# A change to a kernel

A Trainium2 kernel in raw Bass. Each change is traced through the code before it is run; then its result is given, and at the end why.

## The inputs

From the reference program:

~~~python
kernel_name = 'mk_xattn_ffn_d1_seqx_r8_f024b9'
~~~

The reference program's inputs, by name, type and shape:

~~~text
x: float32 [8, 256, 256]
ctx_512: float32 [8, 64, 64]
L0_xattn_Wq: float32 [256, 256]
L0_xattn_Wkv_expand: float32 [512, 64]
L0_xattn_Wout: float32 [256, 256]
L0_ffn_w1: float32 [1024, 256]
L0_ffn_g1: float32 [256]
L0_ffn_w2: float32 [1024, 256]
L0_ffn_g2: float32 [256]
L0_ffn_w3: float32 [256, 1024]
L0_ffn_g3: float32 [1024]
~~~

## The kernel

This version passes the check below. Parts that the changes do not touch are left out, as marked.

~~~python
import concourse.bass as bass
from concourse import mybir
from contextlib import ExitStack
fp32 = mybir.dt.float32
bf16 = mybir.dt.bfloat16
i16 = mybir.dt.int16
ALU = mybir.AluOpType
ACT = mybir.ActivationFunctionType
AX = mybir.AxisListType
P = 128
ROUND = 1.5 * 2.0 ** 23
INT_BIAS = 0x4080
MASKED = -3.0e38
CLIP = 1e-4
def need(engine, semaphore, value):
    if isinstance(value, int) and value <= 0:
        return
    engine.wait_ge(semaphore, value)
def build_program(nc, x_d, ctx_d, wq_d, wkv_d, wout_d, w1_d, g1_d, w2_d, g2_d, w3_d, g3_d, out_d):
    B, S, D = x_d.shape
    SK, L = ctx_d.shape[1:]
    H = w1_d.shape[0]
    NH = 16
    HD = D // NH
    TB = S // P
    DC = D // P
    HC = H // P
    HPC = NH // DC
    PR = HPC // 2
    BD = TB * D
    NT = B * TB
    WN = H * D // P
    BLK = WN // P
    stack = ExitStack()
    with stack:
        def sb(name, shape, dt=fp32):
            return stack.enter_context(nc.sbuf_tensor(name, shape, dt))
        def bank(name, columns=512):
            return stack.enter_context(nc.psum_tensor(name, [P, columns], fp32))
        def sem(name):
            return stack.enter_context(nc.semaphore(name))
        x_sb = sb("x_sb", [P, NT * D])
        wq_in = sb("wq_in", [P, DC, D])
        wout_in = sb("wout_in", [P, DC, D])
        wkv_in = sb("wkv_in", [P, 2 * DC, L])
        ctx_in = sb("ctx_in", [P, B * SK // P, L])
        w_in = sb("w_in", [P, 3 * WN])
        g12 = sb("g12", [P, 2, D])
# ... lines 49 to 55 left out
        wqT = sb("wqT", [P, DC, D])
        woutT = sb("woutT", [P, DC, D])
        wkvT = sb("wkvT", [L, 2 * D])
        ctxT = sb("ctxT", [L, B, 2, SK])
        kT = sb("kT", [P, DC, B * SK])
# ... lines 61 to 75 stand in the diff
        probs = sb("probs", [P, TB, NH * SK])
        half_sum = sb("half_sum", [P, TB, NH, SK // 2])
        row_sum = sb("row_sum", [P, TB, NH])
        recip = sb("recip", [P, TB, NH])
        recip_w = sb("recip_w", [P, TB, D])
        probsT = sb("probsT", [P, 2 * PR, S])
        recipT = sb("recipT", [P, DC, S])
        attnT = sb("attnT", [P, DC, S])
# ... lines 84 to 94 left out
        bank4, bank5, bank6, bank7 = bank("bank4"), bank("bank5"), bank("bank6"), bank("bank7")
        halves = (bank6, bank7)
        down_banks, hT_banks = (bank4, bank7), (bank5, bank6)
        x0_in, x12_in, x_in, wq_ld, ctx_ld, wkv_ld, wout_ld, g_ld = map(sem, (
            "x0_in", "x12_in", "x_in", "wq_ld", "ctx_ld", "wkv_ld", "wout_ld", "g_ld"))
        w_ld = [sem(f"w{i}_ld") for i in (1, 2, 3)]
        ones_set, const_set, ident_set, cast_set = map(sem, (
            "ones_set", "const_set", "ident_set", "cast_set"))
        wqT_done, ctxT_done, wkvT_done, kT_done, v_done, woutT_done = map(sem, (
# ... lines 104 to 111 stand in the diff
            "scores_done", "max_ready", "shifted", "probs_ready", "sums_ready", "recip_ready"))
        recip_wide, kp0_ready, half_ready = sem("recip_wide"), sem("kp0_ready"), sem("half_ready")
        pT_done, pT_ready, pv_done, rT_done, rT_ready, attnT_ready = map(sem, (
            "pT_done", "pT_ready", "pv_done", "rT_done", "rT_ready", "attnT_ready"))
        wo_done, bank4_free = sem("wo_done"), sem("bank4_free")
        abs_done, wsum_done, ws_step, inv_ready, ln_in, ln_out, ath_ready = map(sem, (
            "abs_done", "wsum_done", "ws_step", "inv_ready", "ln_in", "ln_out", "ath_ready"))
        tanh_ready, tern_ready, wT_done, wT_ready = map(sem, (
# ... lines 120 to 123 left out
        def late(b):
            return isinstance(b, int) and AHEAD <= b < B
        def live(b):
            return not isinstance(b, int) or b < B
        xc = sb("xc", [P, TB, D])
        u = sb("u", [P, TB, 2, D])
# ... lines 130 to 132 left out
        fb_ve = sb("fb_ve", [P, TB])
# ... lines 134 to 136 left out
        fb_a = sb("fb_a", [P, TB])
# ... lines 138 to 141 left out
        dq_x = sb("dq_x", [P, B * TB * 2])
        root_x = sb("root_x", [P, B * TB * 2])
        round_c = sb("round_c", [P, 2])
        q_x = sb("q_x", [P, TB, 2, D])
        xqT = sb("xqT", [P, B * TB, 2 * DC, P], bf16)
# ... lines 147 to 154 left out
        bound_x = sb("bound_x", [P, B * TB * 2])
# ... lines 156 to 162 left out
        y = sb("y", [P, 2, D])
        b_bn, b_stats, xc_ready, u_ready, b_ve, b_a, u_max_ready = map(sem, (
            "b_bn", "b_stats", "xc_ready", "u_ready", "b_ve", "b_a", "u_max_ready"))
        um_scaled, mx_ready, m_kept, rmx_ready, qsx_ready, dqx_ready, rootx_ready, boundx_ready = map(sem, (
            "um_scaled", "mx_ready", "m_kept", "rmx_ready", "qsx_ready", "dqx_ready", "rootx_ready", "boundx_ready"))
        qx_ready, xT_done, xqT_ready = map(sem, ("qx_ready", "xT_done", "xqT_ready"))
        up1_done, up2_done, gate_ready, hh_ready, sq_ready, c_ready, cm_ready = map(sem, (
            "up1_done", "up2_done", "gate_ready", "hh_ready", "sq_ready", "c_ready", "cm_ready"))
        bound_ready, w_down_ready, ms_ready, r_ready, mh_ready, rmh_ready, qsh_ready, dqh_ready = map(sem, (
            "bound_ready", "w_down_ready", "ms_ready", "r_ready", "mh_ready", "rmh_ready", "qsh_ready", "dqh_ready"))
        qh_ready, hT_done, hT_ready, down_done, y_ready = map(sem, (
            "qh_ready", "hT_done", "hT_ready", "down_done", "y_ready"))
        stored = (sem("stored_even"), sem("stored_odd"))
        last_c_ready = sem("last_c_ready")
        def low_half(ap):
            return ap.bitcast(bf16).rearrange("p (n two) -> p n two", two=2)[:, :, 0]
        def schedule(engine, slot):
            for T in range(1, 3 * TB):
                slot(T, T % TB, T // TB)
            with engine.Fori(3, B - 2) as j:
                for t in range(TB):
                    slot(TB * j + t, t, j)
            for T in range(NT - 2 * TB, NT + 3):
                slot(T, T % TB, T // TB)
        def live_tile(T):
            return not isinstance(T, int) or 0 <= T < NT
        def last_tile(T):
            return isinstance(T, int) and T == NT - 1
        def tile_cols(b, t, n=D):
            return bass.ds(b * BD + t * D, n)
        with nc.Block() as block:
            @block.sync
            def _(sp):
                def load_x(b0, n):
                    return sp.dma_start(
                        x_sb[:, b0 * BD:(b0 + n) * BD].rearrange("p (n d) -> p n d", d=D),
                        x_d[b0:b0 + n].rearrange("b (t p) d -> p (b t) d", p=P))
                load_x(0, 1).then_inc(x0_in, 16)
                sp.dma_start(ctx_in[:], ctx_d.rearrange("b s l -> (b s) l").rearrange(
# ... lines 202 to 211 stand in the diff
                sp.dma_start(g3b[:], g3_d.partition_broadcast(P)).then_inc(g_ld, 16)
                def store(T, t):
                    need(sp, y_ready, T + 1)
                    sp.dma_start(out_d.rearrange("b s d -> (b s) d")[bass.ds(T * P, P), :],
                                 y[:, t, :]).then_inc(stored[t], 16)
                with sp.Fori(0, B) as j:
                    for t in range(TB):
                        store(TB * j + t, t)
                for t in range(TB):
                    sp.wait_ge(stored[t], 16 * B)
            @block.gpsimd
            def _(pool):
                g = nc.gpsimd
                g.memset(ident[:], 1.0).then_inc(ones_set, 1)
                g.memset(mask_h[:], 0.0).then_inc(ones_set, 1)
# ... lines 227 to 233 stand in the diff
                g.memset(rms_eps[:], 1e-8)
                g.memset(round_c[:, 0:1], ROUND + INT_BIAS)
                g.memset(round_c[:, 1:2], -float(INT_BIAS))
# ... lines 237 to 240 left out
                g.affine_select(out=mask_h[:], in_=mask_h[:], compare_op=ALU.is_ge, fill=MASKED, base=0,
                                pattern=[[0, HPC], [-1, SK]], channel_multiplier=1).then_inc(const_set, 1)
                g.affine_select(out=head_of[:], in_=head_of[:], compare_op=ALU.is_ge, fill=0.0, base=0,
                                pattern=[[-HD, HPC]], channel_multiplier=1).then_inc(ones_set, 1)
                g.affine_select(out=key_half[:, 0:1], in_=key_half[:, 0:1], compare_op=ALU.is_ge, fill=0.0,
                                base=SK - 1, pattern=[[0, 1]], channel_multiplier=-1)
                g.affine_select(out=key_half[:, 1:2], in_=key_half[:, 1:2], compare_op=ALU.is_ge, fill=0.0,
                                base=-SK, pattern=[[0, 1]], channel_multiplier=1)
# ... lines 249 to 264 stand in the diff
                        last = g.tensor_tensor(
                            out=k_diag[:, c, :, :],
                            in0=kT[:, c, bass.ds(b * SK, SK)].unsqueeze(1).to_broadcast([P, HPC, SK]),
                            in1=head_of[:].unsqueeze(2).to_broadcast([P, HPC, SK]), op=ALU.mult)
                    last.then_inc(kp_ready, 1)
                def values(b):
                    need(pool, pv_done, b)
                    v = v_all[:].rearrange("p b d -> p (b d)")[:, bass.ds(b * D, D)]
                    g.tensor_tensor(
                        out=v_pair[:], in0=v.rearrange("p (n h d) -> p n h d", h=2, d=HD),
# ... lines 275 to 288 stand in the diff
                    for t in range(TB):
                        need(pool, probs_ready, 2 * b + t + 1)
                        e = probs[:, t, :].rearrange("p (n h k) -> p n h k", h=2, k=SK // 2)
                        last = g.tensor_tensor(out=half_sum[:, t, :, :], in0=e[:, :, 0, :], in1=e[:, :, 1, :],
                                               op=ALU.add)
                    last.then_inc(half_ready, 1)
                def factor(b):
                    need(pool, b_stats, b + 1)
                    g.tensor_tensor(out=fb_ve[:], in0=fb_mv[:, :, 1], in1=one_eps[:], op=ALU.mult).then_inc(b_ve, 1)
                    need(pool, b_ve, 2 * b + 1)
# ... lines 299 to 305 stand in the diff
                    for t in range(TB):
                        last = g.tensor_tensor(out=u[:, t, :, :],
                                               in0=xc[:, t, :].unsqueeze(1).to_broadcast([P, 2, D]),
                                               in1=g12[:], op=ALU.mult)
                    last.then_inc(u_ready, 1)
                def iteration(j):
                    if from_(j, 2):
# ... lines 313 to 320 stand in the diff
                        values(j + 1)
                        half_sums(j + 1)
                def gained(T, t):
                    need(pool, hh_ready, T + 1)
                    g.tensor_tensor(out=c_h[:, t, :], in0=hh[:, t, :], in1=g3b[:], op=ALU.mult).then_inc(c_ready, 1)
                def scales(T, t, b):
                    now, before = slice(t, t + 1), slice(1 - t, 2 - t)
# ... lines 328 to 330 left out
                    if live_tile(T):
                        need(pool, sq_ready, T + 1)
                        g.tensor_tensor(out=ms_h[:, now], in0=sum_sq[:, now], in1=rms_eps[:],
                                        op=ALU.add).then_inc(ms_ready, 1)
                    if live_tile(T - 1):
                        g.tensor_scalar(m_h[:, before], c_max[:, before], bound_h[:, before], 127.0, ALU.mult,
                                        ALU.max).then_inc(mh_ready, 1)
                    if live_tile(T):
                        need(pool, ms_ready, T + 1)
                        g.tensor_tensor(out=r_h[:, now], in0=ms_h[:, now], in1=neg_half[:, 0:1],
                                        op=ALU.pow).then_inc(r_ready, 1)
                    if live_tile(T - 1):
                        need(pool, mh_ready, T)
                        need(pool, y_ready, T - 2)
                        g.tensor_tensor(out=dq_h[:, before], in0=m_h[:, before], in1=w_down[:],
                                        op=ALU.mult).then_inc(dqh_ready, 1)
                    if live_tile(T):
                        need(pool, r_ready, T + 1)
                        need(pool, boundx_ready, b + 1)
                        g.tensor_tensor(out=bound_h[:, now], in0=r_h[:, now], in1=bound_x[:, bass.ds(2 * T + 1, 1)],
                                        op=ALU.mult).then_inc(bound_ready, 1)
# ... lines 352 to 359 left out
                iteration(0)
                pool.wait_ge(g_ld, 48)
                iteration(1)
                iteration(2)
                with pool.Fori(3, 5) as j:
                    iteration(j)
                iteration(5)
                iteration(6)
# ... lines 368 to 373 left out
            def _(pe):
# ... lines 375 to 377 left out
                def square_T(bank_, w):
                    for kc in range(DC):
                        for oc in range(DC):
                            last = transpose(bank_[:, (kc * DC + oc) * P:(kc * DC + oc + 1) * P],
                                             w[:, oc, kc * P:(kc + 1) * P])
                    return last
                def values_of(b):
                    for n in range(2):
                        last = nc.tensor.matmul((bank4 if b % 4 == 0 else bank7)[:, n * D:(n + 1) * D], ctxT[:, b + n, :, :],
# ... lines 387 to 397 stand in the diff
                    need(pe, rT_ready, b - 2)
                    for oc in range(DC):
                        for kc in range(DC):
                            last = nc.tensor.matmul(bank5[:, oc * S:(oc + 1) * S], wqT[:, kc, oc * P:(oc + 1) * P],
                                                    nT[:, kc, :], start=(kc == 0), stop=(kc == DC - 1))
                    last.then_inc(q_done, 1)
                def scores(b):
                    need(pe, shifted, 2 * b)
                    for c in range(DC):
# ... lines 407 to 412 left out
                    for t in range(TB):
                        for c in range(DC):
                            n = t * DC + c
# ... lines 416 to 418 left out
                def probs_T(b, t):
                    need(pe, probs_ready, 2 * b + t + 1)
                    if t == 0 and live(b + 2):
                        need(pe, nT_ready, b + 3)
                    for g in range(2):
# ... lines 424 to 427 left out
                        for i in range(PR):
                            n = g * PR + i
                            last = transpose(halves[g][:, i * P:(i + 1) * P], probs[:, t, n * P:(n + 1) * P])
                        last.then_inc(pT_done, 1)
                def weigh(b):
# ... lines 433 to 435 left out
                    for c in range(DC):
# ... lines 437 to 441 left out
                def recip_T(b):
                    need(pe, recip_wide, b + 1)
                    if live(b + 2):
                        need(pe, qT_ready, b + 3)
                    for c in range(DC):
# ... lines 447 to 449 left out
                def project(b):
                    need(pe, attnT_ready, b + 1)
                    for t in range(TB):
                        for c in range(DC):
                            last = nc.tensor.matmul(bank4[:, t * D:(t + 1) * D], attnT[:, c, t * P:(t + 1) * P],
                                                    woutT[:, c, :], start=(c == 0), stop=(c == DC - 1))
                    last.then_inc(wo_done, 1)
                def weights_T(i, half):
# ... lines 458 to 462 left out
                    for n in range(BLK // 2):
                        block = half * BLK // 2 + n
                        last = nc.tensor.matmul(bank7[:].bitcast(bf16)[:, n * P:(n + 1) * P],
# ... lines 466 to 468 left out
                def keep_warm(n):
                    for _ in range(n):
# ... lines 471 to 480 stand in the diff
                last.then_inc(ctxT_done, 1)
                pe.wait_ge(wkv_ld, 16)
                for n in range(2 * DC):
                    last = transpose(wide[0:L, n * P:(n + 1) * P], wkv_in[:, n, :])
                last.then_inc(wkvT_done, 1)
                pe.wait_ge(wqT_set, 1)
# ... lines 487 to 489 left out
                for c in range(DC):
# ... lines 491 to 497 left out
                pe.wait_ge(const_set, 3)
                scores(0)
# ... lines 500 to 505 stand in the diff
                    return nc.tensor.matmul(bank_[:].bitcast(bf16)[:, n * P:(n + 1) * P], low_half(q), ident_h[:],
                                            is_transpose=True, start=True, stop=True)
                def tokens_T(b, bank_):
                    need(pe, xqT_ready, b)
                    for t in range(TB):
                        need(pe, qx_ready, 2 * b + t + 1)
                        for w in range(2):
                            for c in range(DC):
                                last = transposed(bank_, q_x[:, t, w, c * P:(c + 1) * P], (t * 2 + w) * DC + c)
                    last.then_inc(xT_done, 1)
                def iteration(j, i=None):
                    first = isinstance(j, int) and j == 0
                    if live(j + 1):
                        scores(j + 1)
# ... lines 520 to 525 stand in the diff
                        need(pe, rT_ready, j)
                        tokens_T(j - 3, bank5)
                    if first:
                        pe.wait_ge(wout_ld, 16)
                        square_T(bank5, wout_in).then_inc(woutT_done, 1)
                    else:
                        project(j - 1)
                    probs_T(j, 1)
                    if first:
                        pe.wait_ge(woutT_set, 1)
                    if from_(j, 3):
                        need(pe, xqT_ready, j - 2)
                    if live(j + 2):
                        query(j + 2)
                    if i is not None:
                        weights_T(i, 0)
                    weigh(j)
                    recip_T(j)
                    if i is not None:
                        weights_T(i, 1)
                    if live(j + 3):
                        normT(j + 3)
                pe.wait_ge(abs_done, 3)
                nc.tensor.matmul(bank6[:, 0:3], ones[:], abs_sum[:], start=True, stop=True).then_inc(wsum_done, 1)
                for j in range(3):
                    iteration(j, j)
                pe.wait_ge(wT_ready, 6)
                with pe.Fori(3, 5) as j:
                    iteration(j)
                iteration(5)
                iteration(6)
                def xqT_cols(T, n):
                    return xqT[:].rearrange("p t n k -> p (t n k)")[:, bass.ds((T * 2 * DC + n) * P, P)]
                def up(T, t, b, w):
                    if w == 0:
                        need(pe, xqT_ready, b + 1)
                        need(pe, gate_ready, T)
                    else:
                        need(pe, hh_ready, T)
                    w_cols = wT[:, w * WN:(w + 1) * WN].rearrange("p (n c k) -> p n c k", c=DC, k=P)
                    for n in range(H // 512):
                        for c in range(DC):
                            last = nc.tensor.matmul(wide[:, (w * 2 + n) * 512:(w * 2 + n + 1) * 512],
                                                    xqT_cols(T, w * DC + c), w_cols[:, 4 * n:4 * n + 4, c, :],
                                                    start=(c == 0), stop=(c == DC - 1))
# ... lines 571 to 577 left out
                def down(T, t):
# ... lines 579 to 582 left out
                    w_cols = wT[:, 2 * WN:3 * WN].rearrange("p (o n k) -> p n o k", o=DC, k=P)
                    for n in range(HC):
                        last = nc.tensor.matmul(down_banks[t][:, 0:D], hT[:, t, n, :], w_cols[:, n, :, :],
                                                start=(n == 0), stop=(n == HC - 1))
                    last.then_inc(down_done, 1)
                def slot(T, t, b):
# ... lines 589 to 596 left out
                    if t == 0 and late(b + AHEAD - 1) and b > 0:
                        need(pe, y_ready, 2 * (b - 1))
                        tokens_T(b + AHEAD - 1, bank7)
                need(pe, shifted, 2 * B)
# ... lines 601 to 608 left out
                tokens_T(4, bank7)
                slot(0, 0, 0)
                project(7)
                tokens_T(5, bank7)
                need(pe, bank4_free, B + 1)
                schedule(pe, slot)
# ... lines 615 to 627 stand in the diff
                def query_copy(b):
                    need(act, q_done, b + 1)
                    need(act, scores_done, 2 * b)
                    a.copy(qT[:].rearrange("p c s -> p (c s)"), bank5[:]).then_inc(qT_ready, 1)
                def probs_T_copy(b, t):
                    for g in range(2):
                        need(act, pT_done, 4 * b + 2 * t + g + 1)
                        a.copy(probsT[:, g * PR:(g + 1) * PR, t * P:(t + 1) * P],
                               halves[g][:].rearrange("p (n s) -> p n s", s=P)).then_inc(pT_ready, 1)
                def recip_widen(b):
                    need(act, recip_ready, b + 1)
                    a.copy(recip_w[:].rearrange("p t (n d) -> p (t n) d", d=HD),
                           recip[:].rearrange("p t n -> p (t n)").unsqueeze(2).to_broadcast(
                               [P, TB * NH, HD])).then_inc(recip_wide, 1)
                def recip_T_copy(b):
                    need(act, rT_done, b + 1)
# ... lines 644 to 650 stand in the diff
                def weight_tanh(i):
# ... lines 652 to 665 stand in the diff
                query_copy(1)
# ... lines 667 to 675 stand in the diff
                    need(act, xT_done, b)
                    for t in range(TB):
                        for w in range(2):
                            last = a.activation(q_x[:, t, w, :], u[:, t, w, :], ACT.Identity,
                                                scale=qs_x[:, t, w:w + 1], bias=round_c[:, 0:1])
                        last.then_inc(qx_ready, 1)
                def tokens_T_copy(b, bank_):
                    need(act, xT_done, b + 1)
                    n = TB * 2 * DC * P
                    a.activation(xqT[:].rearrange("p t n k -> p (t n k)")[:, bass.ds(b * n, n)], bank_[:].bitcast(i16),
                                 ACT.Identity, bias=round_c[:, 1:2]).then_inc(xqT_ready, 1)
                def iteration(j, meanwhile=None):
                    if from_(j, 1):
                        recip_T_copy(j - 1)
                    if live(j + 2):
                        norm_T_copy(j + 2)
                    if from_(j, 3):
                        quantise(j - 3)
                    if meanwhile is not None:
                        meanwhile()
                    recip_widen(j)
                    probs_T_copy(j, 0)
                    if isinstance(j, int) and j == 0:
                        act.wait_ge(woutT_done, 1)
                        a.copy(woutT[:].rearrange("p c s -> p (c s)"), bank5[:]).then_inc(woutT_set, 1)
# ... lines 701 to 708 stand in the diff
                    if live(j + 2):
                        query_copy(j + 2)
                    if live(j + 1):
                        exponentials(j + 1, 0)
                        exponentials(j + 1, 1)
                act.wait_ge(const_set, 3)
                act.wait_ge(inv_ready, 1)
                for j in range(3):
                    iteration(j, lambda: weight_tanh(j))
                with act.Fori(3, 5) as j:
                    iteration(j)
                iteration(5)
                def silu(T, t, b):
                    need(act, up1_done, T + 1)
                    need(act, dqx_ready, b + 1)
                    a.activation(gate[:, t, :], wide[:, 0:H], ACT.Silu,
                                 scale=dq_x[:, bass.ds(2 * T, 1)]).then_inc(gate_ready, 1)
                def square(T, t, b):
                    need(act, hh_ready, T + 1)
                    need(act, rootx_ready, b + 1)
                    a.activation(sq_junk[:, t, :], hh[:, t, :], ACT.Square, scale=root_x[:, bass.ds(2 * T + 1, 1)],
                                 accum_out=sum_sq[:, t:t + 1]).then_inc(sq_ready, 1)
                def hidden_T_copy(T, t):
                    need(act, hT_done, T + 1)
                    a.activation(hT[:, t, :, :].rearrange("p n k -> p (n k)"), hT_banks[t][:].bitcast(i16), ACT.Identity,
                                 bias=round_c[:, 1:2]).then_inc(hT_ready, 1)
                def slot(T, t, b):
# ... lines 736 to 741 left out
                    if t == 1 and late(b + AHEAD - 1) and b > 0:
                        tokens_T_copy(b + AHEAD - 1, bank7)
# ... lines 744 to 761 left out
                tokens_T_copy(4, bank7)
                square(0, 0, 0)
                quantise(5)
                tokens_T_copy(5, bank7)
                schedule(act, slot)
            @block.vector
# ... lines 768 to 781 stand in the diff
                def maximum(b, t):
                    need(dve, scores_done, 2 * b + t + 1)
                    v.tensor_reduce(out=row_max[:, t, :], in_=by_head(wide, t), op=ALU.max,
                                    axis=AX.X).then_inc(max_ready, 1)
                def shift(b, t):
                    need(dve, max_ready, 2 * b + t + 1)
                    need(dve, pT_done, 4 * b - 2 + 2 * t if not isinstance(b, int) or b else 0)
                    v.tensor_tensor(probs[:, t, :].rearrange("p (n k) -> p n k", k=SK), by_head(wide, t),
                                    row_max[:, t, :].unsqueeze(2).to_broadcast([P, NH, SK]),
                                    ALU.subtract).then_inc(shifted, 1)
                def sums(b):
                    need(dve, half_ready, b + 1)
                    v.tensor_reduce(out=row_sum[:], in_=half_sum[:], op=ALU.add, axis=AX.X).then_inc(sums_ready, 1)
# ... lines 795 to 797 left out
                def divide(b):
                    need(dve, pv_done, b + 1)
                    need(dve, rT_ready, b + 1)
                    v.tensor_tensor(attnT[:].rearrange("p c s -> p (c s)"), bank4[:],
                                    recipT[:].rearrange("p c s -> p (c s)"), ALU.mult).then_inc(attnT_ready, 1)
                def residual(b):
                    need(dve, wo_done, b + 1)
                    cols = bass.ds(b * BD, BD)
                    v.tensor_tensor(x_sb[:, cols], bank4[:], x_sb[:, cols], ALU.add).then_inc(bank4_free, 1)
                def ternary(i):
                    need(dve, tanh_ready, i + 1)
                    v.tensor_scalar(w_tern[:], w_tanh[:], ROUND, ROUND, ALU.add, ALU.subtract).then_inc(tern_ready, 1)
                def weights_T_copy(i, half):
                    need(dve, wT_done, 2 * i + half + 1)
                    v.tensor_copy(wT[:, (2 * i + half) * (WN // 2):(2 * i + half + 1) * (WN // 2)],
# ... lines 813 to 829 stand in the diff
                dve.wait_ge(kT_set, 2)
                v.tensor_tensor(k_diag[:, 1, :, :], kT[:, 1, 0:SK].unsqueeze(1).to_broadcast([P, HPC, SK]),
                                head_of[:].unsqueeze(2).to_broadcast([P, HPC, SK]), ALU.mult).then_inc(kp0_ready, 1)
                def values_copy(b, n):
                    dve.wait_ge(v_done, n)
                    v.tensor_copy(v_all[:, b:b + 2, :].rearrange("p b d -> p (b d)"),
                                  (bank4 if b % 4 == 0 else bank7)[:]).then_inc(v_set, 1)
# ... lines 837 to 850 stand in the diff
                    steps[0] += 1
                    instruction.then_inc(ws_step, 1)
# ... lines 853 to 862 stand in the diff
                    need(dve, b_bn, 2 * b + 2)
                def aggregate_sum(b):
                    for t in range(TB):
                        last = v.bn_aggr(fb_mv[:, t, :], fb_bn[:, t, :])
                    last.then_inc(b_stats, 1)
                def centre(b):
                    need(dve, b_stats, b + 1)
                    for t in range(TB):
                        last = v.tensor_scalar(xc[:, t, :], x_sb[:, tile_cols(b, t)], fb_mv[:, t, 0:1], None,
                                               ALU.subtract)
# ... lines 873 to 877 left out
                def scales_1(b):
                    need(dve, b_a, b + 1)
                    need(dve, u_max_ready, b + 1)
                    v.tensor_tensor(m_x[:], u_max[:], fb_a[:].unsqueeze(2).to_broadcast([P, TB, 2]),
                                    ALU.mult).then_inc(um_scaled, 1)
# ... lines 883 to 885 left out
                def scales_3(b):
# ... lines 887 to 890 left out
                    else:
                        v.tensor_copy(m_ahead[:, bass.ds(b * 2 * TB, 2 * TB)],
                                      m_x[:].rearrange("p t w -> p (t w)")).then_inc(m_kept, 1)
                def scales_4(b):
                    need(dve, rmx_ready, b + 1)
                    need(dve, qx_ready, 2 * b)
                    v.scalar_tensor_tensor(out=qs_x[:], in0=rm_x[:], scalar=127.0,
                                           in1=fb_a[:].unsqueeze(2).to_broadcast([P, TB, 2]), op0=ALU.mult,
                                           op1=ALU.mult).then_inc(qsx_ready, 1)
                    if late(b):
                        root_scales(b, 1)
                def product_scales(b, n, m):
                    v.tensor_tensor(dq_x[:, b * 2 * TB:(b + n) * 2 * TB].rearrange("p (t w) -> p t w", w=2), m,
                                    w_ath[:, 0:2].unsqueeze(1).to_broadcast([P, n * TB, 2]),
                                    ALU.mult).then_inc(dqx_ready, n)
# ... lines 906 to 908 left out
                def root_scales(b, n):
                    cols = slice(b * 2 * TB, (b + n) * 2 * TB)
                    need(dve, dqx_ready, b + n)
                    v.tensor_scalar(root_x[:, cols], dq_x[:, cols], float(H) ** -0.5, None,
                                    ALU.mult).then_inc(rootx_ready, n)
                    v.tensor_scalar(bound_x[:, cols], dq_x[:, cols], 127 / CLIP, None,
                                    ALU.mult).then_inc(boundx_ready, n)
                def iteration(j, i=None):
                    front = from_(j, 2)
# ... lines 918 to 930 stand in the diff
                    if from_(j, 1):
                        need(dve, bank4_free, j + 1)
                    shift(j + 1, 0)
                    shift(j + 1, 1)
                    if i is not None:
                        weights_T_copy(i, 0)
                    if isinstance(j, int) and j == B - 2:
                        divide(j)
                    if from_(j, 1):
                        measure_sum(j - 1)
                    if i == 2:
                        weights_T_copy(i, 1)
                    if front:
                        token_max(j - 2)
                        scales_1(j - 2)
                    if from_(j, 1) and not front and i is None:
                        need(dve, b_bn, 2)
                    if from_(j, 1):
                        aggregate_sum(j - 1)
                    if front:
                        scales_2(j - 2)
                    if from_(j, 1):
                        centre(j - 1)
                    if front:
                        scales_3(j - 2)
                    if i is not None and i < 2:
                        weights_T_copy(i, 1)
                    if front:
                        scales_4(j - 2)
                def log_branch():
                    dve.wait_ge(ln_out, 1)
                    step(v.tensor_scalar(log, w_ln[:], 0.5, None, ALU.mult))
                    step(v.tensor_tensor(diff, poly, log, ALU.subtract))
                    step(v.tensor_tensor(diff, diff, small, ALU.mult))
                    step(v.tensor_tensor(w_ath[:], log, diff, ALU.add))
                    v.tensor_scalar(w_ath[:], w_ath[:], 1.0 / 127, None, ALU.mult).then_inc(ath_ready, 1)
                    dve.wait_ge(ath_ready, 1)
                    v.tensor_scalar(w_down[:], w_ath[:, 2:3], CLIP / 127, None, ALU.mult).then_inc(w_down_ready, 1)
                step(v.tensor_tensor(sq, w_s[:], w_s[:], ALU.mult))
                step(v.tensor_scalar(poly, sq, 1.0 / 13, None, ALU.mult))
                for n in (11, 9, 7, 5, 3):
                    step(v.scalar_tensor_tensor(out=poly, in0=poly, scalar=1.0 / n, in1=sq, op0=ALU.add, op1=ALU.mult))
                step(v.scalar_tensor_tensor(out=poly, in0=poly, scalar=1.0, in1=w_s[:], op0=ALU.add, op1=ALU.mult))
                step(v.tensor_scalar(one_minus, w_s[:], -1.0, 1.0, ALU.mult, ALU.add))
                step(v.reciprocal(one_minus, one_minus))
                step(v.tensor_scalar(small, w_s[:], 0.25, None, ALU.is_lt))
                v.scalar_tensor_tensor(out=w_ln[:], in0=w_s[:], scalar=1.0, in1=one_minus, op0=ALU.add,
                                       op1=ALU.mult).then_inc(ln_in, 1)
                iteration(0, 0)
                iteration(1, 1)
                iteration(2, 2)
                with dve.Fori(3, 5) as j:
                    iteration(j)
                iteration(5)
                log_branch()
                kept_product_scales(0, 4)
                iteration(6)
                def gated(T, t):
                    need(dve, gate_ready, T + 1)
                    need(dve, up2_done, T + 1)
                    v.tensor_tensor(hh[:, t, :], gate[:, t, :], wide[:, H:2 * H], ALU.mult).then_inc(hh_ready, 1)
                def gained(T, t):
                    need(dve, hh_ready, T + 1)
                    v.tensor_tensor(c_h[:, t, :], hh[:, t, :], g3b[:], ALU.mult).then_inc(last_c_ready, 1)
                def quantise_hidden(T, t):
                    need(dve, qsh_ready, T + 1)
                    need(dve, hT_done, T - 1)
                    v.tensor_scalar(q_h[:, t, :], c_h[:, t, :], qs_h[:, t:t + 1], ROUND + INT_BIAS, ALU.mult,
                                    ALU.add).then_inc(qh_ready, 1)
# ... lines 1000 to 1009 left out
                def hidden_scale(T, t):
                    one = slice(t, t + 1)
                    need(dve, rmh_ready, T + 1)
                    need(dve, bound_ready, T + 1)
                    v.tensor_scalar(qs_h[:, one], rm_h[:, one], 127.0, bound_h[:, one], ALU.mult, ALU.min).then_inc(qsh_ready, 1)
                def finish(T, t, b):
# ... lines 1016 to 1018 left out
                    v.scalar_tensor_tensor(out=y[:, t, :], in0=down_banks[t][:, 0:D], scalar=dq_h[:, t:t + 1],
                                           in1=x_sb[:, bass.ds(T * D, D)], op0=ALU.mult,
                                           op1=ALU.add).then_inc(y_ready, 1)
# ... lines 1022 to 1089 left out
~~~

## The check

Each version is built for the chip and then run in the instruction-level simulator with its race detector on. The run must end, and the outputs must be finite and agree with the reference within bounds. A version can fail by a data race, a semaphore race, a deadlock, NaN or inf, wrong values, a read of memory that it has not written, or a refusal by the build. The simulator fills memory that was never written with NaN and refuses most reads of bytes that still belong to an earlier tile.

## Change 1, to the kernel above

~~~diff
--- before.py
+++ after.py
@@ -61,15 +61,14 @@
         v_all = sb("v_all", [P, B, D])
         k_diag = sb("k_diag", [P, DC, HPC, SK])
         v_pair = sb("v_pair", [P, 2 * PR, 2, HD])
-        ln_bn = sb("ln_bn", [P, TB, 6])
-        ln_mv = sb("ln_mv", [P, TB, 2])
-        ln_ve = sb("ln_ve", [P, TB])
-        ln_rstd = sb("ln_rstd", [P, TB])
-        ln_nb = sb("ln_nb", [P, TB])
-        neg_half = sb("neg_half", [P, TB])
-        neg_one = sb("neg_one", [P, TB])
-        ln_eps = sb("ln_eps", [P, TB])
-        nrm = sb("nrm", [P, TB, D])
+        wq_bn = sb("wq_bn", [P, DC, 6])
+        wq_mv = sb("wq_mv", [P, DC, 2])
+        ln_bn = sb("ln_bn", [P, NT, 6])
+        ln_mv = sb("ln_mv", [P, NT, 2])
+        ln_ve = sb("ln_ve", [P, NT])
+        ln_rstd = sb("ln_rstd", [P, NT])
+        neg_half = sb("neg_half", [P, NT])
+        ln_eps = sb("ln_eps", [P, NT])
         nT = sb("nT", [P, DC, S])
         qT = sb("qT", [P, DC, S])
         row_max = sb("row_max", [P, TB, NH])
@@ -104,8 +103,9 @@
             "wqT_done", "ctxT_done", "wkvT_done", "kT_done", "v_done", "woutT_done"))
         wqT_set, ctxT_set, wkvT_set, kT_set, v_set, woutT_set = map(sem, (
             "wqT_set", "ctxT_set", "wkvT_set", "kT_set", "v_set", "woutT_set"))
-        bn_done, stats_done, ve_done, rstd_done, nb_done, n_ready = map(sem, (
-            "bn_done", "stats_done", "ve_done", "rstd_done", "nb_done", "n_ready"))
+        wq_bn_done, wq_mean_done, wq_centred = map(sem, ("wq_bn_done", "wq_mean_done", "wq_centred"))
+        bn_done, stats_done, ve_done, rstd_done = map(sem, (
+            "bn_done", "stats_done", "ve_done", "rstd_done"))
         nT_done, nT_ready, q_done, qT_ready, kp_ready, vp_ready = map(sem, (
             "nT_done", "nT_ready", "q_done", "qT_ready", "kp_ready", "vp_ready"))
         scores_done, max_ready, shifted, probs_ready, sums_ready, recip_ready = map(sem, (
@@ -202,10 +202,10 @@
                     "(n p) l -> p n l", p=P)).then_inc(ctx_ld, 16)
                 sp.dma_start(wkv_in[:], wkv_d.rearrange("(n p) l -> p n l", p=P)).then_inc(wkv_ld, 16)
                 load_x(1, 2).then_inc(x12_in, 16)
+                load_x(3, B - 3).then_inc(x_in, 16)
                 for i, w in enumerate((w1_d, w2_d, w3_d)):
                     sp.dma_start(w_in[:, i * WN:(i + 1) * WN].rearrange("p (n c) -> p n c", c=w.shape[1]),
                                  w.rearrange("(n p) c -> p n c", p=P)).then_inc(w_ld[i], 16)
-                load_x(3, B - 3).then_inc(x_in, 16)
                 sp.dma_start(wout_in[:], wout_d.rearrange("(n p) l -> p n l", p=P)).then_inc(wout_ld, 16)
                 sp.dma_start(g12[:, 0, :], g1_d.partition_broadcast(P)).then_inc(g_ld, 16)
                 sp.dma_start(g12[:, 1, :], g2_d.partition_broadcast(P)).then_inc(g_ld, 16)
@@ -227,7 +227,6 @@
                 g.memset(head_of[:], 1.0).then_inc(ones_set, 1)
                 g.memset(key_half[:], 1.0).then_inc(ones_set, 1)
                 g.memset(neg_half[:], -0.5)
-                g.memset(neg_one[:], -1.0)
                 g.memset(ln_eps[:], 1e-5)
                 g.memset(one_eps[:], 1.0 + 1e-8)
                 g.memset(eps_eps[:], 1e-13)
@@ -249,16 +248,14 @@
                 pool.wait_ge(ones_set, 5)
                 g.affine_select(out=head_of[:], in_=head_of[:], compare_op=ALU.is_ge, fill=0.0, base=HD - 1,
                                 pattern=[[HD, HPC]], channel_multiplier=-1).then_inc(const_set, 1)
-                def norm(b):
-                    need(pool, stats_done, b + 1)
-                    g.tensor_tensor(out=ln_ve[:], in0=ln_mv[:, :, 1], in1=ln_eps[:], op=ALU.add).then_inc(ve_done, 1)
-                    need(pool, ve_done, b + 1)
-                    need(pool, n_ready, b)
-                    g.tensor_tensor(out=ln_rstd[:], in0=ln_ve[:], in1=neg_half[:], op=ALU.pow).then_inc(rstd_done, 1)
-                    need(pool, rstd_done, b + 1)
-                    g.tensor_tensor(out=ln_nb[:], in0=ln_mv[:, :, 0], in1=ln_rstd[:], op=ALU.mult).then_inc(nb_done, 1)
-                    need(pool, nb_done, 2 * b + 1)
-                    g.tensor_tensor(out=ln_nb[:], in0=ln_nb[:], in1=neg_one[:], op=ALU.mult).then_inc(nb_done, 1)
+                def row_scales(wave, b, n):
+                    cols = slice(b * TB, (b + n) * TB)
+                    pool.wait_ge(stats_done, b + n)
+                    g.tensor_tensor(out=ln_ve[:, cols], in0=ln_mv[:, cols, 1], in1=ln_eps[:, cols],
+                                    op=ALU.add).then_inc(ve_done, 1)
+                    pool.wait_ge(ve_done, wave)
+                    g.tensor_tensor(out=ln_rstd[:, cols], in0=ln_ve[:, cols], in1=neg_half[:, cols],
+                                    op=ALU.pow).then_inc(rstd_done, 1)
                 def keys(b):
                     need(pool, scores_done, 2 * b)
                     for c in range(1 if isinstance(b, int) and b == 0 else DC):
@@ -275,14 +272,14 @@
                         in1=key_half[:].unsqueeze(1).unsqueeze(3).to_broadcast([P, 2 * PR, 2, HD]),
                         op=ALU.mult).then_inc(vp_ready, 1)
                 pool.wait_ge(const_set, 3)
-                norm(0)
+                row_scales(1, 0, 1)
                 pool.wait_ge(kT_set, 2)
                 keys(0)
+                row_scales(2, 1, 2)
                 pool.wait_ge(v_set, 1)
                 values(0)
-                norm(1)
                 keys(1)
-                norm(2)
+                row_scales(3, 3, B - 3)
                 pool.wait_ge(v_set, 4)
                 def half_sums(b):
                     need(pool, sums_ready, b)
@@ -299,7 +296,7 @@
                     g.tensor_tensor(out=fb_ve[:], in0=fb_ve[:], in1=eps_eps[:], op=ALU.add).then_inc(b_ve, 1)
                     need(pool, b_ve, 2 * b + 2)
                     need(pool, qsx_ready, b)
-                    g.tensor_tensor(out=fb_a[:], in0=fb_ve[:], in1=neg_half[:], op=ALU.pow).then_inc(b_a, 1)
+                    g.tensor_tensor(out=fb_a[:], in0=fb_ve[:], in1=neg_half[:, 0:TB], op=ALU.pow).then_inc(b_a, 1)
                 def scaled(b):
                     need(pool, xc_ready, b + 1)
                     need(pool, qx_ready, 2 * b)
@@ -313,8 +310,6 @@
                         factor(j - 2)
                     if live(j + 2):
                         keys(j + 2)
-                    if live(j + 3):
-                        norm(j + 3)
                     if from_(j, 2):
                         scaled(j - 2)
                     if live(j + 1):
@@ -387,11 +382,10 @@
                                                 wkvT[:, D:2 * D], start=True, stop=True)
                     last.then_inc(v_done, 1)
                 def normT(b):
-                    need(pe, n_ready, b + 1)
                     for kc in range(DC):
                         for t in range(TB):
                             last = transpose(bank6[:, kc * S + t * P:kc * S + (t + 1) * P],
-                                             nrm[:, t, kc * P:(kc + 1) * P])
+                                             x_sb[:, bass.ds(b * BD + t * D + kc * P, P)])
                     last.then_inc(nT_done, 1)
                 def query(b):
                     need(pe, nT_ready, b + 1)
@@ -471,10 +465,11 @@
                         nc.tensor.matmul(wide[:, 1536:1536 + P], ones[:], ones[:], start=True, stop=True)
                 pe.wait_ge(const_set, 1)
                 keep_warm(4)
-                pe.wait_ge(wq_ld, 16)
+                pe.wait_ge(x0_in, 16)
+                normT(0)
+                keep_warm(5)
+                pe.wait_ge(wq_centred, 1)
                 square_T(bank7, wq_in).then_inc(wqT_done, 1)
-                keep_warm(5)
-                normT(0)
                 pe.wait_ge(ctx_ld, 16)
                 for n in range(B * SK // P):
                     last = transpose(bank4[0:L, n * P:(n + 1) * P], ctx_in[:, n, :])
@@ -500,6 +495,7 @@
                 pe.wait_ge(v_set, 2)
                 values_of(4)
                 values_of(6)
+                pe.wait_ge(x12_in, 16)
                 normT(1)
                 query(1)
                 def transposed(bank_, q, n):
@@ -520,6 +516,7 @@
                     if first:
                         pe.wait_ge(inv_ready, 1)
                         normT(2)
+                        pe.wait_ge(x_in, 16)
                         pe.wait_ge(v_set, 4)
                     probs_T(j, 0)
                     if from_(j, 3):
@@ -615,13 +612,6 @@
             @block.scalar
             def _(act):
                 a = nc.scalar
-                def normalise(b):
-                    need(act, nb_done, 2 * b + 2)
-                    need(act, nT_done, b)
-                    for t in range(TB):
-                        last = a.activation(nrm[:, t, :], x_sb[:, tile_cols(b, t)], ACT.Identity,
-                                            scale=ln_rstd[:, t:t + 1], bias=ln_nb[:, t:t + 1])
-                    last.then_inc(n_ready, 1)
                 def norm_T_copy(b):
                     need(act, nT_done, b + 1)
                     a.copy(nT[:].rearrange("p c s -> p (c s)"), bank6[:]).then_inc(nT_ready, 1)
@@ -644,7 +634,8 @@
                     a.copy(recipT[:].rearrange("p c s -> p (c s)"), bank5[:]).then_inc(rT_ready, 1)
                 def exponentials(b, t):
                     need(act, shifted, 2 * b + t + 1)
-                    a.activation(probs[:, t, :], probs[:, t, :], ACT.Exp).then_inc(probs_ready, 1)
+                    a.activation(probs[:, t, :], probs[:, t, :], ACT.Exp,
+                                 scale=ln_rstd[:, bass.ds(2 * b + t, 1)]).then_inc(probs_ready, 1)
                 def abs_sums(i):
                     a.activation(wT[:, bass.ds(i * WN, WN)], w_in[:, bass.ds(i * WN, WN)], ACT.Abs,
                                  accum_out=abs_sum[:, bass.ds(i, 1)]).then_inc(abs_done, 1)
@@ -652,14 +643,14 @@
                     a.activation(w_tanh[:], w_in[:, bass.ds(i * WN, WN)], ACT.Tanh,
                                  scale=w_inv[:, bass.ds(i, 1)]).then_inc(tanh_ready, 1)
                 act.dma_start(wq_in[:], wq_d.rearrange("(n p) l -> p n l", p=P)).then_inc(wq_ld, 16)
-                normalise(0)
                 norm_T_copy(0)
+                act.wait_ge(wqT_done, 1)
+                a.copy(wqT[:].rearrange("p c s -> p (c s)"), bank7[:]).then_inc(wqT_set, 1)
                 query_copy(0)
                 act.wait_ge(kT_done, 1)
                 a.copy(kT[:, 1, :], wide[:, 1536:2048]).then_inc(kT_set, 1)
                 for i in range(3):
                     if i == 2:
-                        normalise(1)
                         norm_T_copy(1)
                     act.wait_ge(w_ld[i], 16)
                     abs_sums(i)
@@ -667,9 +658,10 @@
                 for n, bank_ in ((4, bank4), (6, bank7)):
                     act.wait_ge(v_done, n // 2 + 1)
                     a.copy(v_all[:, n:n + 2, :].rearrange("p b d -> p (b d)"), bank_[:]).then_inc(v_set, 1)
+                act.wait_ge(rstd_done, 1)
                 exponentials(0, 0)
                 exponentials(0, 1)
-                normalise(2)
+                act.wait_ge(rstd_done, 3)
                 def quantise(b):
                     need(act, u_ready, b + 1)
                     need(act, qsx_ready, b + 1)
@@ -701,8 +693,6 @@
                     if from_(j, 3):
                         tokens_T_copy(j - 3, bank5)
                     probs_T_copy(j, 1)
-                    if live(j + 3):
-                        normalise(j + 3)
                     if isinstance(j, int) and j == B - 3:
                         act.wait_ge(ln_in, 1)
                         a.activation(w_ln[:], w_ln[:], ACT.Ln).then_inc(ln_out, 1)
@@ -768,14 +758,12 @@
             def _(dve):
                 v = nc.vector
                 def measure(b):
-                    need(dve, stats_done, b)
-                    need(dve, nb_done, 2 * b)
-                    for t in range(TB):
-                        v.bn_stats(ln_bn[:, t, :], x_sb[:, tile_cols(b, t)]).then_inc(bn_done, 1)
+                    for t in range(TB):
+                        v.bn_stats(ln_bn[:, TB * b + t, :], x_sb[:, tile_cols(b, t)]).then_inc(bn_done, 1)
                     need(dve, bn_done, 2 * b + 2)
                 def aggregate(b):
                     for t in range(TB):
-                        last = v.bn_aggr(ln_mv[:, t, :], ln_bn[:, t, :])
+                        last = v.bn_aggr(ln_mv[:, TB * b + t, :], ln_bn[:, TB * b + t, :])
                     last.then_inc(stats_done, 1)
                 def by_head(ap, t):
                     return ap[:].rearrange("p (t n k) -> p t n k", t=TB, k=SK)[:, t, :, :]
@@ -813,17 +801,30 @@
                                   bank7[:].bitcast(bf16)).then_inc(wT_ready, 1)
                 dve.wait_ge(ident_set, 1)
                 v.tensor_copy(ident_h[:], ident[:]).then_inc(cast_set, 1)
+                dve.wait_ge(wq_ld, 16)
+                for c in range(DC):
+                    v.bn_stats(wq_bn[:, c, :], wq_in[:, c, :]).then_inc(wq_bn_done, 1)
+                dve.wait_ge(wq_bn_done, DC)
+                for c in range(DC):
+                    last = v.bn_aggr(wq_mv[:, c, :], wq_bn[:, c, :])
+                last.then_inc(wq_mean_done, 1)
+                dve.wait_ge(wq_mean_done, 1)
+                for c in range(DC):
+                    last = v.tensor_scalar(wq_in[:, c, :], wq_in[:, c, :], wq_mv[:, c, 0:1], float(HD) ** -0.5,
+                                           ALU.subtract, ALU.mult)
+                last.then_inc(wq_centred, 1)
                 dve.wait_ge(x0_in, 16)
                 measure(0)
                 aggregate(0)
-                dve.wait_ge(wqT_done, 1)
-                v.tensor_scalar(wqT[:].rearrange("p c s -> p (c s)"), bank7[:], float(HD) ** -0.5, None,
-                                ALU.mult).then_inc(wqT_set, 1)
                 dve.wait_ge(ctxT_done, 1)
                 v.tensor_copy(ctxT[:], bank4[0:L, :].rearrange("p (b k) -> p b k", k=SK).unsqueeze(2).to_broadcast(
                     [L, B, 2, SK])).then_inc(ctxT_set, 1)
                 dve.wait_ge(wkvT_done, 1)
                 v.tensor_copy(wkvT[:], wide[0:L, 0:512]).then_inc(wkvT_set, 1)
+                dve.wait_ge(x12_in, 16)
+                for b in (1, 2):
+                    measure(b)
+                    aggregate(b)
                 dve.wait_ge(kT_done, 1)
                 v.tensor_copy(kT[:, 0, :], wide[:, 1024:1536]).then_inc(kT_set, 1)
                 dve.wait_ge(const_set, 3)
@@ -837,14 +838,16 @@
                 values_copy(0, 1)
                 values_copy(2, 2)
                 v.memset(w_tmp[:], 0.0).then_inc(bank4_free, 1)
-                dve.wait_ge(x12_in, 16)
-                measure(1)
-                aggregate(1)
+                dve.wait_ge(x_in, 16)
+                measure(3)
+                aggregate(3)
                 maximum(0, 0)
                 maximum(0, 1)
                 shift(0, 0)
                 shift(0, 1)
-                measure(2)
+                for b in range(4, B):
+                    measure(b)
+                    aggregate(b)
                 dve.wait_ge(wsum_done, 1)
                 steps = [0]
                 def step(instruction):
@@ -853,10 +856,8 @@
                     dve.wait_ge(ws_step, steps[0])
                 sq, poly, one_minus, log, diff, small = (w_tmp[:, n, :] for n in range(6))
                 step(v.tensor_scalar(w_s[:], bank6[:, 0:3], 1.0 / (H * D), None, ALU.mult))
-                aggregate(2)
                 step(v.tensor_scalar(w_inv[:], w_s[:], 1e-8, None, ALU.add))
                 v.reciprocal(w_inv[:], w_inv[:]).then_inc(inv_ready, 1)
-                dve.wait_ge(x_in, 16)
                 def measure_sum(b):
                     for t in range(TB):
                         v.bn_stats(fb_bn[:, t, :], x_sb[:, tile_cols(b, t)]).then_inc(b_bn, 1)
@@ -918,13 +919,9 @@
                     sums(j)
                     if from_(j, 1):
                         divide(j - 1)
-                    if live(j + 3):
-                        measure(j + 3)
                     maximum(j + 1, 0)
                     if i is not None:
                         ternary(i)
-                    if live(j + 3):
-                        aggregate(j + 3)
                     if from_(j, 1):
                         residual(j - 1)
                     maximum(j + 1, 1)
~~~

### Trace

1. The hunks in order.
- Buffers: `ln_nb`, `neg_one` and `nrm` go. `ln_*`, `neg_half` and `ln_eps` grow to NT = 16 columns. `wq_bn` and `wq_mv` arrive.
- Semaphores: `nb_done` and `n_ready` go. Three `wq_*` ones arrive.
- SP: `load_x(3, B - 3)` moves ahead of the weight loads.
- Pool: `norm(b)` becomes `row_scales` in three waves. `factor` slices `neg_half[:, 0:TB]`.
- PE: `normT` transposes `x_sb` directly into bank6 with no wait. `normT(0)` precedes `square_T(bank7, wq_in)`, which waits `wq_centred`. Waits on `x0_in`, `x12_in` and `x_in` are added.
- ACT: `normalise` goes. The `wqT` copy moves here. Exp takes `scale=ln_rstd[...]`. Waits on `rstd_done` 1 and 3 are added.
- DVE: wq is centred and scaled in place. All LN measures move into the prologue.

2. Is the algebra the same? `wq_in[p, oc, :]` holds output row oc*128+p over 256 inputs, and `bn_stats`/`bn_aggr` give that row's mean. Subtracting it gives sum((w - wbar)x) = sum(w(x - xbar)). The factor `float(HD) ** -0.5` that DVE applied at the `wqT` copy is now op1 of the same `tensor_scalar`. The remaining factor rstd is positive and belongs to a token, and tokens are the partitions of `probs[:, t, :]`. So Exp(rstd*(s - max)) is the same softmax numerator. Column 2*b + t matches `ln_rstd[:, TB*b + t]` with TB = 2.

3. Does the mask survive scaling? Masked scores are near -3e38. With rstd above about 1.13 the product passes fp32 range and becomes -inf inside the activation. The Trainium skill's ScalarE page says the special case for Exp at -Inf, taken after the affine, is 0. Nothing stores -inf, so the written value is 0 as before.

4. Who writes the new operands before their first read? DVE waits `wq_ld` 16, then issues two `bn_stats`. It waits `wq_bn_done` 2, then `bn_aggr`. It waits `wq_mean_done` 1, then the in-place update, and `wq_centred` follows on the second one. PE waits `wq_centred` before reading. The pointer scalar is fp32 [P,1] and starts on the same quadrant. Each same-engine read-after-write has its semaphore.

5. LN statistics. `measure(0)` waits `bn_done` 2, b=1 waits 4, b=3 waits 8 and b=7 waits 16. The calls run in order 0 to 7, so the counts match. `stats_done` reaches 8. Pool wave 1 covers columns 0:2 at `stats_done` 1, wave 2 covers 2:6 at 3, and wave 3 covers 6:16 at 8. `ve_done` is waited at 1, 2 and 3. ACT waits `rstd_done` 1 before `exponentials(0, ·)` and 3 before the iterations and the code after them, which read columns 2 to 15. The DVE reads of `x_sb` wait `x0_in`, `x12_in` and `x_in` in turn.

6. Can the prologue deadlock? PE `normT(0)` needs only a DMA and the constants. ACT `norm_T_copy(0)` follows it. ACT's `wqT` copy needs `square_T`, hence DVE centring, which needs `wq_ld` and `ident_set`. PE later waits `wqT_set`, and `query(0)` needs `nT_ready` 1. Both come from ACT work that is already free to run. DVE's measures 1 and 2 need `x12_in` and, ahead of it, `ctxT_done` and `wkvT_done`, none of which waits for Pool's wave 2, so that wave, sitting between `keys(0)` and `values(0)`, is fed. DVE's measures 4 to 7 come after `shift(0, 1)`, which needs `scores(0)`. Pool's wave 3 needs those measures and `keys(1)` (`scores_done` 2). ACT's wait for `rstd_done` 3 comes after `exponentials(0, 1)`, and no DVE measure needs that wait to clear. No cycle.

7. Removing `n_ready` also removed an indirect ACT→PE ordering. Is bank6 still safe?
- `normT(1)`: PE has passed `query(0)`, which waits `need(pe, nT_ready, b + 1)`, so ACT's first bank6 read is complete.
- `normT(2)`: `pe.wait_ge(inv_ready, 1)` follows DVE's read of `bank6[:, 0:3]`, and `query(1)` had waited `nT_ready` 2.
- `normT(j+3)`, for instance j=3 writing b=6: bank6 was last read by `probs_T_copy(3, 1)`. `weigh(3)` precedes it on PE and consumes that copy's `probsT`. Its wait lines are left out, but before the change the preceding `n_ready` covered only the prior iteration, so it must already have carried its own wait.
- Next writer: `probs_T(4, 0)` waits `nT_ready` 7, which is `norm_T_copy(6)`. At j=4, b=7 is the last one, and iterations 5 and 6 have `live(j + 3)` false.

8. Other banks that `n_ready` used to cover. `query(1)` overwrites bank5 after `query_copy(0)`: it waits `nT_ready` 2, and ACT issues `norm_T_copy(1)` after `query_copy(0)` on a strict FIFO. `square_T(bank5, wout_in)` needs `query_copy(1)` finished: PE waits `v_set` 4, and the ACT value copies that produce 3 and 4 come after `query_copy(1)`. Bank7 holding wqT is rewritten by `values_of(2)` only after `wqT_set`.

9. `nT` being overwritten: `norm_T_copy(b)` waits `nT_done` b+1, and `normT(b)` follows `query(b-1)` on PE, where matmuls complete in order. `x_sb` being overwritten: `residual(b)` waits `wo_done` b+1, from `project(b)`, long after `normT(b)`. The DVE reads for b were already waited through `bn_done`.

10. Did `nb_done`/`stats_done` order anything between Pool and DVE? `fb_mv` is rewritten by `aggregate_sum(j-1)`. `scales_1(j-2)` first waits `b_a` j-1, so Pool's `factor(j-2)` has read it. For `half_sum`, Pool waits `sums_ready`. For `recip`, rewriting in iteration j comes after `half_ready` j+1, hence after `probs_ready` 2j+2, which ACT issues after `recip_widen(j-1)`. Its own lines 795 to 797 are unseen, but that chain suffices if it follows `sums`.

11. Legality. The register-offset stationary operand `x_sb[:, bass.ds(...)]` has the form of `xqT_cols`, and the Exp scale pointer has the form of `dq_x[:, bass.ds(2 * T, 1)]`. `pow` on sliced [P,n] operands stays in SBUF on Pool. ACT reads 512 fp32 from one bank. SBUF use shrinks, since `nrm` alone frees 2 KiB per partition.

12. Weighing. No fault is found. The riskiest access is `normT(j+3)` writing bank6 without a wait of its own. It rests on `weigh(j)` consuming `probsT` first, with `need(pe, nT_ready, b + 3)` closing the other side. Smaller risks are the overflow of the masked product and rounding flips in the later quantisation. The forecast is a pass.

Verdict before the run: it passes the check (chance of passing: 86 in 100).

### Result

The version was refused by the build.

~~~text
AssertionError: a register-held lhsT / LDWEIGHTS address is not supported with float32 operands
  line 551, in _: iteration(j)
  line 544, in iteration: normT(j + 3)
  line 387, in normT: last = transpose(bank6[:, kc * S + t * P:kc * S + (t + 1) * P],
  line 371, in transpose: return nc.tensor.matmul(out, in_, ident[0:n, 0:n], is_transpose=True, start=True, stop=True)
~~~

## Trying a fix

The message refuses a stationary operand that is float32 and whose address is held in a register. Change 1 made `normT` transpose `x_sb[:, bass.ds(b * BD + t * D + kc * P, P)]` instead of the fixed buffer `nrm`. `transpose` passes that slice as lhsT. Inside `pe.Fori(3, 5)`, `normT(j + 3)` makes its offset a register value, and `x_sb` is fp32. Step 11 compared it with `xqT_cols`, but `xqT` is bf16. The other printed `normT` calls have integer `b`, and no other printed float32 lhsT has a register offset. A repair has to give PE fixed offsets. The loop covers only j = 3 and 4, so unrolling it on PE supplies them for b = 6 and 7. A staging copy would bring back the buffer and handshake that the change removed.

~~~diff
--- before.py
+++ after.py
@@ -548,5 +548,5 @@
                     iteration(j, j)
                 pe.wait_ge(wT_ready, 6)
-                with pe.Fori(3, 5) as j:
+                for j in range(3, 5):
                     iteration(j)
                 iteration(5)
~~~

With integer j, both `normT` calls have constant addresses, while PE's order and semaphore counts stay as they were. `iteration` already runs with integers 0, 1, 2, 5 and 6, and `live(j + 3)` holds for 3 and 4. The later `schedule` loop reads bf16 `xqT` and is untouched. The risk is a race or value fault that the build refusal hid, chiefly bank6 reuse resting on left-out waits in `weigh`; a pass is likely. Chance of passing: 86 in 100.

The patched version produced NaN or inf.

~~~text
NonfiniteError: dt.float32@probs_set:[[2048, 128], [1, 1024]]_scaled_and_biased has 768 nonfinite elements, 0.5859375%
~~~

### A second try, on top of the first

The build now accepts the kernel, so the first fault is gone. A second one that it hid shows: the scaled input of an activation over `probs` has 768 nonfinite elements. `exponentials` now multiplies by `ln_rstd` inside Exp. `mask_h` puts `MASKED` = -3.0e38 where key k exceeds partition p, and after `shift` such a score is still about -3.0e38. The fp32 limit is about 3.403e38, so an rstd above 1.134 gives -inf. The count would fit one row: partition 15 masks 48 of 64 keys, times 16 heads is 768. Step 3 saw the overflow but relied on Exp giving 0 there; the check refuses it. A repair needs a fill that stays finite under any rstd and still gives 0. With `ln_eps` 1e-5, rstd is at most about 316.

~~~diff
--- before.py
+++ after.py
@@ -11,5 +11,5 @@
 ROUND = 1.5 * 2.0 ** 23
 INT_BIAS = 0x4080
-MASKED = -3.0e38
+MASKED = -1.0e30
 CLIP = 1e-4
 def need(engine, semaphore, value):
~~~

At the largest rstd the product is about -3.2e32, which is finite, and at any ordinary rstd Exp still gives 0. Ordinary scores vanish when added to -1.0e30 in fp32, as before, and the row maximum never comes from a masked key, since key 0 is always open. No order or count changes. What remains is a later fault not yet reached, such as a bank6 race or rounding flips in the quantisation, and a left-out use of `MASKED`. Chance of passing: 87 in 100.

The patched version passed the check.

The build accepts the unrolled PE loop, as the first run already showed, and the smaller `MASKED` removes the nonfinite values; the patched version was not run on a chip. The first try cures the refusal, with no order added and the change kept; only PE's two-pass hardware loop is given up. The second only quiets the check: by the Trainium skill's ScalarE page Exp gives 0 for -Inf after the affine, so with either fill the masked probabilities on a chip should be 0. That masked scores still stand near the fill after `shift`, and that one row explains 768, rests partly on left-out lines of `scores`.

## Why change 1 failed

The first rule comes from the build: a float32 stationary operand needs an address known when the program is built. Before the change ACT's `normalise` made the batch choice, and PE transposed a fixed buffer.

The second comes from the check: an activation's scaled and biased input must be finite, even where the function would map it to 0. Before, rstd was applied ahead of the mask and Exp had no scale.

On a chip. The build refuses this version, so no program exists and nothing reaches a chip.

The trace in hindsight. Step 11 went wrong: "The register-offset stationary operand `x_sb[:, bass.ds(...)]` has the form of `xqT_cols`". It compared the form of the index and skipped the dtype. No printed fp32 stationary operand in the passing kernel depends on the loop register, which made the operand new in kind, yet step 12 did not list it among the risks.

Step 3 saw that the masked product can overflow and closed it through the result of Exp at -Inf. That speaks for the value written, not for the value that enters the function, and the first try's run shows that the check looks at the latter. Step 12 rated the overflow a smaller risk.

Step 7 inferred that `weigh` carries its own wait, since its wait lines are left out. The run of the patched version, which leaves `weigh` and the text of `normT` as they are in change 1, reported no race.

To carry over. When a change moves a batch index into a matmul's or transpose's lhsT, check whether any call sits in a register loop and whether the operand is float32; a bf16 operand with the same register index is no precedent. When a scale moves past a mask, multiply the mask's fill by the largest scale and check that it stays finite.
